# A change to a kernel

A Trainium2 kernel in raw Bass. Each change is traced through the code before it is run; then its result is given, and at the end why.

## The inputs

The reference program's inputs, by name, type and shape:

~~~text
x: float32 [16, 128, 512]
ctx_1024: float32 [16, 2048, 512]
L0_xattn_wq: float32 [512, 512]
L0_xattn_bq: float32 [512]
L0_xattn_wk: float32 [512, 512]
L0_xattn_bk: float32 [512]
L0_xattn_wv: float32 [512, 512]
L0_xattn_bv: float32 [512]
L0_xattn_wo: float32 [512, 512]
L0_xattn_bo: float32 [512]
L0_attn_in_proj_w: float32 [2048, 512]
L0_attn_conv_w: float32 [1024, 4]
L0_attn_conv_b: float32 [1024]
L0_attn_x_proj_w: float32 [64, 1024]
L0_attn_dt_proj_w: float32 [1024, 32]
L0_attn_dt_proj_b: float32 [1024]
L0_attn_A_log: float32 [1024, 16]
L0_attn_D: float32 [1024]
L0_attn_out_proj_w: float32 [512, 1024]
L0_attn_mlp_w1: float32 [2048, 512]
L0_attn_mlp_b1: float32 [2048]
L0_attn_mlp_w2: float32 [512, 2048]
L0_attn_mlp_b2: float32 [512]
L0_attn_norm1_w: float32 [512]
L0_ffn_cond: float32 [4, 2048, 256]
L0_ffn_mask: float32 [4, 2048]
L0_ffn_W_shared: float32 [512, 512]
L0_ffn_W_expert: float32 [512, 512]
L0_ffn_W_gate: float32 [512, 7]
L0_ffn_bias: float32 [512]
~~~

## The kernel

This version passes the check below. Parts that the changes do not touch are left out, as marked.

~~~python
from contextlib import ExitStack
import numpy as np
import concourse.bass as bass
from concourse import mybir
F32 = mybir.dt.float32
F32R = mybir.dt.float32r
ALU = mybir.AluOpType
ACT = mybir.ActivationFunctionType
AX = mybir.AxisListType
P = 128
LN_EPS = 1e-5
RMS_EPS = 1e-6
class Chain:
    def __init__(self, eng, sem):
        self.eng, self.sem, self.base, self.n = eng, sem, 0, 0
# ... lines 16 to 20 left out
        self.base, self.n = i * per_iteration + before, 0
    def leave(self, per_iteration, iterations, before):
        assert self.n == per_iteration, (self.n, per_iteration)
        self.base, self.n = 0, before + per_iteration * iterations
def cross_attention(nc, x, wq_t, bq, ctx_t, wk_t, wv_t, bk, bv, bo, q_dram, attn_dram, x_dram, heads, semaphores):
    batches, width, keys = ctx_t.shape
    chunks = width // P
# ... lines 28 to 43 left out
    group = 4
    q_steps = batches // group
    T = group * queries
    assert q_steps == 4 and x.shape == (batches, queries, width)
    with ExitStack() as ctx:
        def sb(name, shape, dt=F32):
            return ctx.enter_context(nc.sbuf_tensor(name, shape, dt))
        def sem(name):
            return semaphores.enter_context(nc.semaphore(name))
# ... lines 53 to 72 left out
        stats, moments = sb("q_stats", [P, group, 6]), sb("q_moments", [P, group, 2])
        rstd = sb("q_rstd", [P, group])
        bo_rows = sb("bo_rows", [P, width])
# ... lines 76 to 84 left out
        xn = prob_sums[:]
        scores = ctx.enter_context(nc.psum_tensor("scores", [P, BANKS, QW], F32))
        misc = scores[:, 0, :]
        turned_ps, q_ps = scores[:, 0:group, :], scores[:, group:group + 2, :]
# ... lines 89 to 91 left out
        wk_loaded, wv_loaded, bias_loaded = sem("a_wk_loaded"), sem("a_wv_loaded"), sem("a_bias_loaded")
# ... lines 93 to 102 left out
        summed, pv_done = sem("a_summed"), sem("pv_done")
# ... lines 104 to 109 left out
        xn_ready, turned = sem("q_xn_ready"), sem("q_turned")
# ... lines 111 to 117 stand in the diff
        q_v = q_dram.rearrange("(s b) p g t -> s p b g t", b=group)
# ... lines 119 to 126 left out
        def run_sync(sp):
# ... lines 128 to 138 left out
            for dst, src in ((bq_sb, bq), (bk_sb, bk), (bv_sb, bv)):
                sp.dma_start(dst[:], src).then_inc(bias_loaded, 16)
            sp.dma_start(v_sb[:, 0:chunks, :], wk_t.rearrange("(k p) o -> p k o", p=P)).then_inc(wk_loaded, 16)
# ... lines 142 to 148 stand in the diff
            sp.wait_ge(q_stored, 16)
# ... lines 150 to 186 left out
        def run_gpsimd(pool):
# ... lines 188 to 204 left out
            def add_bo(i):
                pool.wait_ge(x_tile_loaded, (i + 1) * 16)
                pool.tensor_tensor(x_tile, x_tile, bo_rows[:], ALU.add).then_inc(bo_added, 1)
            for i in range(q_steps):
# ... lines 209 to 215 stand in the diff
            with pool.Fori(1, batches) as i:
# ... lines 217 to 222 left out
        def run_scalar(act):
# ... lines 224 to 229 left out
            def take_queries(i, g):
                if g == 0 and i > 0:
                    act.wait_ge(q_stored, i * 16)
                act.wait_ge(product_ready, i * chunks + g + 1)
# ... lines 234 to 240 stand in the diff
                if i + 1 < q_steps:
# ... lines 242 to 277 left out
            def split_weights(n, loaded, hi, lo):
                dve.wait_ge(loaded, 16)
                raw = v_sb[:, n * chunks:(n + 1) * chunks, :]
                dve.tensor_copy(hi[:], raw).then_inc(weights_high, 1)
                dve.wait_ge(weights_high, n + 1)
                dve.tensor_tensor(lo[:], raw, hi[:].bitcast(F32), ALU.subtract).then_inc(weights_split, 1)
# ... lines 284 to 578 left out
def mamba(nc, x, attn_dram, wo_t, w_in_t, conv_w, conv_b, w_x_t, w_dt_t, dt_b, a_log, d_skip,
          w_out_t, norm_w, x1_dram, zm_dram, semaphores):
    batches, seq, width = x.shape
    inner = w_out_t.shape[0]
    taps = conv_w.shape[2]
    rank = w_dt_t.shape[0]
    states = a_log.shape[2]
    chunks, inner_chunks = width // P, inner // P
    group = 2
    steps = batches // group
    T = group * seq
    pairs = inner_chunks // 2
    SG = 2
    groups = states // SG
    units = groups * pairs
    rows = rank + 2 * states
# ... lines 595 to 601 left out
    POOL_LOW = (26, 31)
    POOL_DT_H0 = 30
    ACT_LOG1, ACT_SQUARES, ACT_XN, ACT_XN_T, ACT_SCALE, ACT_TAP, ACT_U = 1, 8, 7, 9, 13, (11, 12, 14, 16), 17
    ACT_Z, ACT_DBC, ACT_ABS, ACT_EXP = (18, 20, 26, 29), 19, (22, 25), (23, 28)
    ACT_ROUND, ACT_LOG0, ACT_GATE = (24, 30), 27, 4
# ... lines 607 to 613 stand in the diff
        def sb(name, shape, dt=F32):
            return ctx.enter_context(nc.sbuf_tensor(name, shape, dt))
        def psum(name, shape):
# ... lines 617 to 626 stand in the diff
        zeros = sb("b_zeros", [P, SG * 2 * group])
        stats, moments = sb("b_stats", [P, group, 6]), sb("b_moments", [P, group, 2])
        eps_ln, eps_rms = sb("b_eps_ln", [P, group]), sb("b_eps_rms", [P, group])
        minus_half = sb("b_minus_half", [P, group])
# ... lines 631 to 653 stand in the diff
        y_ps = psum("b_y", [P, 512])
        work = psum("b_work", [P, 3, 512])
# ... lines 656 to 664 left out
        z_product, z_taken = sem("b_z_product"), sem("b_z_taken")
        u_ready, gate_ready = sem("b_u_ready"), sem("b_gate_ready")
# ... lines 667 to 673 left out
        dt_ready, dt_u_ready = sem("b_dt_ready"), sem("b_dt_u_ready")
        decay_ready = sem("b_decay_ready")
        drive_ready = sem("b_drive_ready")
        scanned = sem("b_scanned")
        y_part, y_part_pool = sem("b_y_part"), sem("b_y_part_pool")
        summed = sem("b_summed")
        y_ready = sem("b_y_ready")
        out_ready, sum_ready = sem("b_out_ready"), sem("b_sum_ready")
# ... lines 682 to 687 left out
        x_v, x1_v, zm_v = (t.rearrange("(s b) t d -> s t b d", b=group) for t in (x, x1_dram, zm_dram))
# ... lines 689 to 704 left out
        def run_steps(eng, front, body, finish):
            front(0, 0)
            body(0, 0, True, False)
            for i in range(1, steps - 1):
# ... lines 709 to 715 stand in the diff
# ... lines 716 to 755 left out
            def body(i, par, first, last):
# ... lines 757 to 762 left out
                for g in range(groups - LATE_GROUPS, groups):
                    if not first:
                        wait_for_c_product(sp, i - 1, LAST_PAIR_AT + g)
# ... lines 766 to 771 stand in the diff
                if not last:
                    store_bc(j)
                    for g in range(groups - LATE_GROUPS):
# ... lines 775 to 787 stand in the diff
# ... lines 788 to 806 left out
            def weigh_out(t):
                pool.wait_ge(out_loaded, OUT_LOADED)
                pool.wait_ge(squared, (t + 1) * group)
                make_rstd(t, out_rstd, mean_sq[:], eps_rms, out_rstd_ready)
                pool.tensor_tensor(mix[:], mix[:], norm_sb[:].unsqueeze(1).to_broadcast([P, group, width]),
                                   ALU.mult).then_inc(weighted, 1)
# ... lines 813 to 838 left out
            def body(i, par, first, last):
                j = i + 1
                for m in range(units):
# ... lines 842 to 863 left out
                    if not last:
                        if m == POOL_RSTD:
                            norm_rstd(j)
                        if m in POOL_LOW:
                            rounding_error(j, POOL_LOW.index(m))
# ... lines 869 to 876 stand in the diff
                    act.wait_ge(sum_ready, t * group + b + 1)
                    act.activation(squares, mix[:, b, :], ACT.Square, scale=float(width) ** -0.5,
                                   accum_out=mean_sq[:, b:b + 1]).then_inc(squared, 1)
                    act.wait_ge(squared, t * group + b + 1)
            def scale_out(t):
                act.wait_ge(weighted, t + 1)
                for b in range(group):
                    ins = act.activation(mix[:, b, :], mix[:, b, :], ACT.Copy, scale=out_rstd[:, b:b + 1])
                ins.then_inc(zm_ready, 1)
# ... lines 886 to 905 left out
            def silu_u(j, par):
                for h in range(2):
                    act.wait_ge(x_taken, j * pairs + (h + 1) * (pairs // 2))
                    hc = slice(h * half, (h + 1) * half)
                    ins = act.activation(u[:, par, hc, :], u[:, par, hc, :], ACT.Silu)
# ... lines 911 to 921 stand in the diff
                    act.wait_ge(bc_stored, j * 16)
                act.copy(dt_low[0:rank, :], work[0:rank, 0, 0:T])
                act.copy(bc_rows[rank:rows, :], work[rank:rows, 0, 0:T]).then_inc(dbc_ready, 1)
# ... lines 925 to 963 left out
            def body(i, par, first, last):
                j = i + 1
                for m in range(units):
# ... lines 967 to 990 left out
                    else:
                        if m == ACT_SQUARES:
                            take_squares(i - 1)
# ... lines 994 to 999 stand in the diff
# ... lines 1000 to 1011 left out
                    if m in ACT_ROUND:
                        round_sum(j, ACT_ROUND.index(m))
                    if m == ACT_LOG0:
# ... lines 1015 to 1024 stand in the diff
            dve.sem_inc(y_ready, 1)
# ... lines 1026 to 1059 left out
            def end_pair(i, par, p):
# ... lines 1061 to 1068 stand in the diff
                if not last:
                    dve.wait_ge(dt_ready, t * 2 + 4)
                for b in range(group):
                    dve.wait_ge(out_ready, t * group + b + 1)
                    dve.tensor_tensor(mix[:, b, :], work[:, b, :], xn[:, par, b, :], ALU.add).then_inc(sum_ready, 1)
# ... lines 1074 to 1087 left out
            def body(i, par, first, last):
                j = i + 1
                chain.base, chain.n = (i + 1) * FRONT_LINKS, 0
                for m in range(units):
# ... lines 1092 to 1117 left out
                    if m in DVE_CONV:
# ... lines 1119 to 1128 stand in the diff
            pe.wait_ge(wo_loaded, WO_LOADED)
# ... lines 1130 to 1187 left out
            def project_out(i, par, p, last):
                pe.wait_ge(y_ready, i * pairs + p + 2)
                if p == 0:
                    pe.wait_ge(out_loaded, OUT_LOADED)
# ... lines 1192 to 1198 stand in the diff
            def front(j, par):
# ... lines 1200 to 1218 left out
            def body(i, par, first, last):
                j = i + 1
                for m in range(units):
# ... lines 1222 to 1235 left out
                    if not last:
# ... lines 1237 to 1246 left out
                        if m in PE_IN_Z:
# ... lines 1248 to 1258 stand in the diff
    chunks, hidden_chunks = width // P, hidden // P
    group = 2
    steps = batches // group
    T = group * P
    LOWEST = -3.4e38
    LAG = 3
    piece = 2
# ... lines 1266 to 1272 stand in the diff
            return ctx.enter_context(nc.sbuf_tensor(name, shape, dt))
# ... lines 1274 to 1317 stand in the diff
        h_hi_ready, h_lo_ready = sem("c_h_hi_ready"), sem("c_h_lo_ready")
# ... lines 1319 to 1324 left out
        w_s_loaded, w_s_high, w_s_split = sem("c_w_s_loaded"), sem("c_w_s_high"), sem("c_w_s_split")
        gate_ready, gate_taken = sem("c_gate_ready"), sem("c_gate_taken")
        logits_ready, exp_ready = sem("c_logits_ready"), sem("c_exp_ready")
# ... lines 1328 to 1366 stand in the diff
            def body(i, par, first, last):
                if first:
                    return
                if not last:
                    sp.wait_ge(mix_ready, i * group + group)
                    sp.dma_start(zm[:, 1 - par], zm_v[i + 1]).then_inc(zm_loaded, 16)
                sp.wait_ge(ffn_taken, i * group + 1)
                sp.dma_start(out_v[i - 1], out_sb[:]).then_inc(out_stored, 16)
                sp.wait_ge(out_stored, (i + 1) * 16)
                sp.dma_start(x1[:], x1_v[i]).then_inc(x1_loaded, 16)
            run_steps(sp, body)
# ... lines 1378 to 1386 stand in the diff
            pool.memset(minus_half[:], -0.5).then_inc(ready, 1)
            pool.memset(logits[:], LOWEST).then_inc(ready, 1)
# ... lines 1389 to 1403 stand in the diff
                pool.tensor_tensor(out[:], out[:], minus_half[:], ALU.pow).then_inc(done, 1)
            def body(t, par, first, last):
                pool.wait_ge(consts_loaded, CONSTS_LOADED)
# ... lines 1407 to 1412 stand in the diff
                make_rstd(t, rstd, moments[:, :, 1], eps_ln, rstd_ready)
# ... lines 1414 to 1421 stand in the diff
                    act.wait_ge(zm_turned, i * group + b + 1)
                    act.copy(zm_hi[:, :, b * P:(b + 1) * P],
                             turned_ps[:, b, :].rearrange("p (k t) -> p k t", t=P)).then_inc(zm_hi_ready, 1)
            def take_squares(t):
                for b in range(group):
                    act.wait_ge(mix_ready, t * group + b + 1 + group)
                    act.activation(squares, mix[:, b, :], ACT.Square, scale=float(width) ** -0.5,
                                   accum_out=mean_sq[:, b:b + 1]).then_inc(squared, 1)
                    act.wait_ge(squared, t * group + b + 1)
# ... lines 1431 to 1436 left out
            def exponentials(t):
                act.wait_ge(logits_ready, t + 1)
                for b in range(group):
                    ins = act.activation(exps[:, b, :], top[:, b, :], ACT.Exp, bias=neg_top[:, b:b + 1],
# ... lines 1441 to 1447 stand in the diff
                    act.wait_ge(h_lo_ready, i * hidden_chunks + m + 1)
# ... lines 1449 to 1454 stand in the diff
                    if m == ACT_XF:
# ... lines 1456 to 1460 left out
            run_steps(act, body)
# ... lines 1462 to 1488 stand in the diff
                    dve.wait_ge(zm_hi_ready, i * group + b + 1)
                    dve.tensor_tensor(zm_lo[:, :, cols], turned_ps[:, b, :].rearrange("p (k t) -> p k t", t=P),
                                      zm_hi[:, :, cols].bitcast(F32), ALU.subtract).then_inc(zm_lo_ready, 1)
# ... lines 1492 to 1551 left out
            def finish(t, b):
                dve.wait_ge(ffn_ready, t * group + b + 1)
                chain(dve.scalar_tensor_tensor(out_sb[:, b, :], experts_ps[:, 1, :], token_weight[:, b:b + 1],
# ... lines 1555 to 1571 stand in the diff
# ... lines 1572 to 1580 left out
                    if m == DVE_WEIGHTS:
# ... lines 1582 to 1592 stand in the diff
            take_gate(steps - 1)
# ... lines 1594 to 1601 stand in the diff
                if waits:
# ... lines 1603 to 1621 left out
# ... lines 1622 to 1627 stand in the diff
# ... lines 1628 to 1656 left out
            def expert(t, b):
                for k in range(chunks):
                    ins = pe.matmul(experts_ps[:, 1, :], xf_t[:, k, b * P:(b + 1) * P], w_e[:, k, :],
# ... lines 1660 to 1665 stand in the diff
                    if m >= LAG:
# ... lines 1667 to 1683 left out
            gate(steps - 1)
# ... lines 1685 to 1690 stand in the diff
# ... lines 1691 to 1693 left out
    x1_dram = nc.dram_tensor("x1_scratch", (batches, seq, width), F32).ap()
    zm_dram = nc.dram_tensor("zm_scratch", (batches, seq, width), F32).ap()
    with ExitStack() as semaphores:
        attention = cross_attention(nc, i["x"], i["xattn_wq"], i["xattn_bq"], i["ctx"], i["xattn_wk"], i["xattn_wv"],
                                    i["xattn_bk"], i["xattn_bv"], i["xattn_bo"], q_dram, attn_dram, x_dram, 16,
                                    semaphores)
# ... lines 1700 to 1728 stand in the diff
# ... lines 1729 to 1755 left out
~~~

## The check

Each version is built for the chip and then run in the instruction-level simulator with its race detector on. The run must end, and the outputs must be finite and agree with the reference within bounds. A version can fail by a data race, a semaphore race, a deadlock, NaN or inf, wrong values, a read of memory that it has not written, or a refusal by the build. The simulator fills memory that was never written with NaN and refuses most reads of bytes that still belong to an earlier tile. The race detector takes semaphore waits and drains, with what follows from them, as order. Queue order serves between TensorE's matmuls and transposes, except in the row-tile case below; on another engine it does not order a compute instruction's write after an earlier compute instruction's read, whatever the distance. It also counts as data races, when nothing orders them, two engines on one PSUM bank and 32-partition quadrant, reads included; two matmuls from different row tiles of one tiling mode into one bank and quadrant; and two Pool instructions in which different Q7 cores both read or both write the same 16 partitions, the cores being counted from each operand's start partition. A wait on an engine's compute instruction covers its earlier compute instructions. Most reads of SBUF or PSUM bytes last written under another tensor's name are refused, padding included.

## Change 1, to the kernel above

~~~diff
--- before.py
+++ after.py
@@ -111,7 +111,7 @@
         xn_hi_ready, xn_lo_ready = sem("q_xn_hi_ready"), sem("q_xn_lo_ready")
         product_ready, q_ready = sem("q_product_ready"), sem("q_ready")
         q_stored = sem("q_stored")
-        bo_loaded, x_tile_loaded = sem("a_bo_loaded"), sem("a_x_tile_loaded")
+        x_tile_loaded = sem("a_x_tile_loaded")
         bo_added, x_stored = sem("a_bo_added"), sem("a_x_stored")
         ctx_v = ctx_t.rearrange("b (k p) s -> b p k s", p=P)
         x_v = x.rearrange("(s b) t d -> s t b d", b=group)
@@ -142,7 +142,7 @@
             sp.dma_start(v_sb[:, chunks:2 * chunks, :], wv_t.rearrange("(k p) o -> p k o", p=P)
                          ).then_inc(wv_loaded, 16)
             load_x(2)
-            sp.dma_start(bo_rows[:], bo.partition_broadcast(P)).then_inc(bo_loaded, 16)
+            sp.dma_start(bo_rows[:], bo.partition_broadcast(P)).then_inc(bias_loaded, 16)
             sp.wait_ge(xn_ready, 1)
             load_x(3)
             store_queries(0)
@@ -209,7 +209,7 @@
                 make_rstd(i)
             low_part(0, 0)
             low_part(1, 1)
-            pool.wait_ge(bo_loaded, 16)
+            pool.wait_ge(bias_loaded, 4 * 16)
             add_bo(0)
             for s in range(2, blocks):
                 low_part(s, s % 2)
@@ -234,7 +234,7 @@
                 act.activation(q_out[:, :, g, :], q_ps[:, g % 2, :].rearrange("p (b t) -> p b t", t=P),
                                ACT.Identity, bias=bq_sb[:, g:g + 1]).then_inc(q_ready, 1)
             high_queries(0)
-            act.wait_ge(bias_loaded, 3 * 16)
+            act.wait_ge(bias_loaded, 4 * 16)
             for i in range(q_steps):
                 take_queries(i, 0)
                 take_queries(i, 1)
@@ -607,7 +607,7 @@
     ACT_FIRST_Z = (0, 1, 2)
     DVE_SUM, DVE_X1, DVE_CONV = 5, (2, 4), (11, 12, 13, 15)
     LATE_GROUPS = 3
-    POOL_C, POOL_C_LAST = (10, 11, 12, 16, 19), (9, 12, 17, 20, 25, 28)
+    POOL_C, POOL_C_LAST = (10, 11, 12, 16, 19), (9, 12, 26, 28)
     C_BEHIND = 2
     bc_dram = nc.dram_tensor("bc_scratch", (steps, 2 * states, T), F32).ap()
     with ExitStack() as ctx:
@@ -617,10 +617,7 @@
             return ctx.enter_context(nc.psum_tensor(name, shape, F32))
         def sem(name):
             return semaphores.enter_context(nc.semaphore(name))
-        wo = sb("b_wo", [P, chunks, width])
-        w_in = sb("b_w_in", [P, chunks, 2 * inner])
-        w_x = sb("b_w_x", [P, inner_chunks, rows])
-        w_dt = sb("b_w_dt", [rank + 1, inner])
+        xn = sb("b_xn", [P, 2, group, width])
         conv_w_sb, conv_b_sb = sb("b_conv_w", [P, inner_chunks, taps]), sb("b_conv_b", [P, inner_chunks])
         a_neg, d_sb = sb("b_a", [P, inner_chunks, states]), sb("b_d", [P, inner_chunks])
         ident = sb("b_ident", [P, P])
@@ -631,23 +628,27 @@
         wait_taker = sb("b_wait_taker", [P, 1])
         shift_ln = sb("b_shift_ln", [P, group])
         rstd, out_rstd, mean_sq = sb("b_rstd", [P, group]), sb("b_out_rstd", [P, group]), sb("b_mean_sq", [P, group])
+        wo = sb("b_wo", [P, chunks, width])
+        w_in = sb("b_w_in", [P, chunks, 2 * inner])
+        w_x = sb("b_w_x", [P, inner_chunks, rows])
+        w_dt = sb("b_w_dt", [rank + 1, inner])
         dt_low = sb("b_dt_low", [rank + 1, T])
         attn = sb("b_attn", [P, group, chunks, P])
         x1 = sb("b_x1", [P, group, width])
-        xn = sb("b_xn", [P, 2, group, width])
         xn_t = sb("b_xn_t", [P, chunks, T])
         u = sb("b_u", [P, 2, inner_chunks, T])
-        gate = sb("b_gate", [P, 2, inner_chunks, T])
-        bc_rows = sb("b_bc_rows", [rows, T])
+        gate_even = sb("b_gate_even", [P, inner_chunks, T])
         dt = sb("b_dt", [P, 2, inner_chunks, T])
         dt_u = sb("b_dt_u", [P, inner_chunks, T])
         bc = sb("b_bc", [P, groups, 2, SG, T])
         drive = sb("b_drive", [P, 4, SG, 2, T])
+        bc_rows = sb("b_bc_rows", [rows, T])
         mix = sb("b_mix", [P, group, width])
+        norm_sb = sb("b_norm", [P, width])
         spare = sb("b_spare", [P, group * width])
         d_diag = sb("b_d_diag", [P, inner_chunks, P])
         w_out = sb("b_w_out", [P, inner_chunks, width])
-        norm_sb = sb("b_norm", [P, width])
+        gate = (gate_even, sb("b_gate_odd", [P, inner_chunks, T]))
         e_neg = (x1[:].rearrange("p b d -> p (b d)"), mix[:].rearrange("p b d -> p (b d)"))
         e_round = (attn[:].rearrange("p b g t -> p (b g t)"), spare[:])
         squares = spare[:, 0:width]
@@ -709,7 +710,7 @@
                 body(i, i % 2, False, False)
             body(steps - 1, 1, False, True)
             finish()
-        def run_sync(sp, store_last, wait_for_scores):
+        def run_sync(sp, store_last, wait_for_scores, load_first):
             sp.sem_inc(zm_stored, 32)
             sp.dma_start(attn[:], attn_v[0]).then_inc(attn_loaded, 16)
             wo_v = wo_t.rearrange("(k p) o -> p k o", p=P)
@@ -766,6 +767,11 @@
                     load_bc(i, g)
                 if not last:
                     store_x1(j)
+                else:
+                    sp.wait_ge(dt_ready, i * 2 + 1)
+                    sp.wait_ge(z_product, steps * pairs)
+                    load_first(lambda unit: sp.wait_ge(scanned, i * units + unit + 1),
+                               lambda unit: sp.wait_ge(summed, i * units + unit + 1 + 4))
                 if not first:
                     sp.wait_ge(zm_ready, i)
                     sp.dma_start(zm_v[i - 1], mix[:]).then_inc(zm_stored, 16)
@@ -775,13 +781,16 @@
                         wait_for_c_product(sp, i, LAST_PAIR_AT + g)
                         load_bc(j, g)
             def finish():
+                sp.wait_ge(summed, steps * units + 4)
+            run_steps(sp, front, body, finish)
+            def store_last_zm():
                 sp.wait_ge(zm_ready, steps)
                 sp.dma_start(zm_v[steps - 1], mix[:]).then_inc(zm_stored, 16)
                 sp.wait_ge(x1_stored, 16 * steps)
                 sp.wait_ge(zm_stored, 16 * (steps + 2))
-            run_steps(sp, front, body, finish)
+            return store_last_zm
         WO_LOADED, X_HALF_LOADED, Z_HALF_LOADED, LOADED, OUT_LOADED = (16 * n for n in (2, 2 + chunks, chunks, 5, 2))
-        def run_gpsimd(pool):
+        def run_gpsimd(pool, in_last_step):
             pool.memset(ident[:], 0.0).then_inc(ready, 1)
             pool.wait_ge(ready, 1)
             pool.affine_select(out=ident[:], in_=ident[:], compare_op=ALU.not_equal, fill=1.0, base=0,
@@ -869,8 +878,11 @@
                         if m == POOL_DT_H0:
                             make_dt(j, 1 - par, 0)
                             make_dt_u(j, 1 - par, 0)
-            run_steps(pool, front, body, lambda: weigh_out(steps - 1))
-        def run_scalar(act):
+                    else:
+                        in_last_step(m)
+            run_steps(pool, front, body, lambda: None)
+            return lambda: weigh_out(steps - 1)
+        def run_scalar(act, in_last_step):
             act.wait_ge(ready, 7)
             def take_squares(t):
                 for b in range(group):
@@ -911,11 +923,11 @@
                 ins.then_inc(u_ready, 1)
             def take_z(j, par, n):
                 act.wait_ge(z_product, j * pairs + n + 1)
-                act.copy(gate[:, par, 2 * n:2 * n + 2, :],
+                act.copy(gate[par][:, 2 * n:2 * n + 2, :],
                          work[:, z_bank(n), :].rearrange("p (c t) -> p c t", t=T)).then_inc(z_taken, 1)
             def silu_gate(j, par):
                 act.wait_ge(z_taken, (j + 1) * pairs)
-                act.activation(gate[:, par], gate[:, par], ACT.Silu).then_inc(gate_ready, 1)
+                act.activation(gate[par][:], gate[par][:], ACT.Silu).then_inc(gate_ready, 1)
             def take_dbc(j, first):
                 act.wait_ge(dbc_product, j + 1)
                 if not first:
@@ -994,6 +1006,7 @@
                         if m == ACT_SCALE:
                             scale_out(i - 1)
                     if last:
+                        in_last_step(m)
                         continue
                     if m == ACT_XN:
                         layernorm(j, 1 - par)
@@ -1015,10 +1028,8 @@
                         log(j, 0)
                     if m in ACT_Z:
                         take_z(j, 1 - par, ACT_Z.index(m))
-            def finish():
-                take_squares(steps - 1)
-                scale_out(steps - 1)
-            run_steps(act, front, body, finish)
+            run_steps(act, front, body, lambda: None)
+            return lambda: take_squares(steps - 1), lambda: scale_out(steps - 1)
         FRONT_LINKS = group + pairs * (taps - 2)
         def run_vector(dve, divide_last):
             chain = Chain(dve, dve_order)
@@ -1061,8 +1072,8 @@
                 dve.wait_ge(summed, i * units + (p + 1) * groups + 4)
                 dve.wait_ge(gate_ready, i + 1)
                 pair = slice(2 * p, 2 * p + 2)
-                dve.tensor_tensor(gate[:, par, pair, :], y_ps[:].rearrange("p (c t) -> p c t", t=T),
-                                  gate[:, par, pair, :], ALU.mult).then_inc(y_ready, 1)
+                dve.tensor_tensor(gate[par][:, pair, :], y_ps[:].rearrange("p (c t) -> p c t", t=T),
+                                  gate[par][:, pair, :], ALU.mult).then_inc(y_ready, 1)
             def add_input(t, par, last):
                 dve.wait_ge(zm_stored, t * 16 + 32)
                 dve.wait_ge(xn_ready, t + 1)
@@ -1119,10 +1130,8 @@
                         convolve(j, 1 - par, DVE_CONV.index(m))
                 if not last:
                     assert chain.n == FRONT_LINKS, chain.n
-            def finish():
-                end_pair(steps - 1, 1, pairs - 1)
-                add_input(steps - 1, 1, True)
-            run_steps(dve, front, body, finish)
+            run_steps(dve, front, body, lambda: end_pair(steps - 1, 1, pairs - 1))
+            return lambda: add_input(steps - 1, 1, True)
         def run_tensor(pe, values_last, attention_done):
             pe.sem_inc(summed, 4)
             pe.wait_ge(ready, 7)
@@ -1192,7 +1201,7 @@
                     pe.wait_ge(t_taken, (i + (1 if last else 2)) * 2)
                 for b in range(group):
                     for c in (2 * p, 2 * p + 1):
-                        ins = pe.matmul(work[:, b, :], gate[:, par, c, b * P:(b + 1) * P], w_out[:, c, :],
+                        ins = pe.matmul(work[:, b, :], gate[par][:, c, b * P:(b + 1) * P], w_out[:, c, :],
                                         start=(c == 0), stop=(c == inner_chunks - 1))
                     if p == pairs - 1:
                         ins.then_inc(out_ready, 1)
@@ -1248,11 +1257,12 @@
                             project_in_z(j, PE_IN_Z.index(m) // 2, PE_IN_Z.index(m) % 2)
                     if m in PE_OUT:
                         project_out(i, par, PE_OUT.index(m), last)
-            def finish():
-                project_out(steps - 1, 1, pairs - 1, True)
-            run_steps(pe, front, body, finish)
+            run_steps(pe, front, body, lambda: None)
+            def sum_added(eng):
+                eng.wait_ge(sum_ready, steps * group)
+            return lambda: project_out(steps - 1, 1, pairs - 1, True), sum_added
         return run_sync, run_gpsimd, run_scalar, run_vector, run_tensor
-def feed_forward(nc, x1_dram, zm_dram, w1_t, b1, w2_t, b2, norm_w, w_gate, w_shared_t, w_expert_t, bias, out):
+def feed_forward(nc, x1_dram, zm_dram, w1_t, b1, w2_t, b2, norm_w, w_gate, w_shared_t, w_expert_t, bias, out, semaphores):
     batches, _, width = x1_dram.shape
     hidden = w2_t.shape[0]
     gates = w_gate.shape[1]
@@ -1266,7 +1276,8 @@
     pieces = hidden_chunks // piece
     assert gates == 7 and steps % 2 == 0
     PE_TURN, PE_GATE, PE_SHARED, PE_EXPERT = 6, 8, (9, 12), (11, 13)
-    ACT_SQUARES, ACT_XF, ACT_EXP = 1, 7, 10
+    ACT_SQUARES, ACT_XF, ACT_EXP, ACT_SCALE = 1, 7, 10, 2
+    ACT_HIGH, POOL_LOW, LATE = (8, 9, 10, 11, 12, 13, 14, 15), (14, 17, 20, 23), 25
     DVE_ADD, DVE_X2, DVE_XF, DVE_GATE, DVE_WEIGHTS, DVE_OUT = 0, 3, 5, 9, 11, (11, 14)
     with ExitStack() as ctx:
         def sb(name, shape, dt=F32):
@@ -1274,44 +1285,52 @@
         def psum(name, shape):
             return ctx.enter_context(nc.psum_tensor(name, shape, F32))
         def sem(name):
-            return ctx.enter_context(nc.semaphore(name))
-        w1_hi, w1_lo = sb("c_w1_hi", [P, chunks, hidden], F32R), sb("c_w1_lo", [P, chunks, hidden], F32R)
-        w2_hi, w2_lo = sb("c_w2_hi", [P, hidden_chunks, width], F32R), sb("c_w2_lo", [P, hidden_chunks, width], F32R)
-        w_s_hi, w_s_lo = sb("c_w_s_hi", [P, chunks, width], F32R), sb("c_w_s_lo", [P, chunks, width], F32R)
-        w_e = sb("c_w_e", [P, chunks, width])
+            return semaphores.enter_context(nc.semaphore(name))
+        mix = sb("c_mix", [P, group, width])
+        b2_sb, norm_sb, bias_sb = sb("c_b2", [P, width]), sb("c_norm", [P, width]), sb("c_bias", [P, width])
         w_g = sb("c_w_g", [P, chunks, gates])
-        b1_sb = sb("c_b1", [P, hidden_chunks])
-        b2_sb, norm_sb, bias_sb = sb("c_b2", [P, width]), sb("c_norm", [P, width]), sb("c_bias", [P, width])
+        mean_sq = sb("c_mean_sq", [P, group])
+        rms_rstd, rstd = sb("c_rms_rstd", [P, group]), sb("c_rstd", [P, group])
+        stats, moments = sb("c_stats", [P, group, 6]), sb("c_moments", [P, group, 2])
+        top = sb("c_top", [P, group, 8])
+        neg_top, exps, exp_sum = sb("c_neg_top", [P, group]), sb("c_exps", [P, group, 8]), sb("c_exp_sum", [P, group])
+        two, two_sum, token_weight = sb("c_two", [P, group, 2]), sb("c_two_sum", [P, group]), sb("c_tw", [P, group])
+        wait_taker = sb("c_wait_taker", [P, 1])
+        w1_hi = sb("c_w1_hi", [P, chunks, hidden], F32R)
+        with nc.sbuf_tensor("c_w1_raw", [P, chunks, hidden], F32) as w1_raw:
+            pass
+        w1_lo = sb("c_w1_lo", [P, chunks, hidden], F32R)
         ident = sb("c_ident", [P, P])
         eps_ln, eps_rms = sb("c_eps_ln", [P, group]), sb("c_eps_rms", [P, group])
         minus_half = sb("c_minus_half", [P, group])
-        wait_taker = sb("c_wait_taker", [P, 1])
+        logits, b1_sb = sb("c_logits", [P, group, 8]), sb("c_b1", [P, hidden_chunks])
         zm = sb("c_zm", [P, 2, group, width])
         zm_hi, zm_lo = sb("c_zm_hi", [P, chunks, T], F32R), sb("c_zm_lo", [P, chunks, T], F32R)
+        w2_hi = sb("c_w2_hi", [P, hidden_chunks, width], F32R)
+        with nc.sbuf_tensor("c_w2_raw", [P, hidden_chunks, width], F32) as w2_raw:
+            pass
+        w2_lo = sb("c_w2_lo", [P, hidden_chunks, width], F32R)
+        w_s_hi = sb("c_w_s_hi", [P, chunks, width], F32R)
+        with nc.sbuf_tensor("c_w_s_raw", [P, chunks, width], F32) as w_s_raw:
+            pass
+        w_s_lo = sb("c_w_s_lo", [P, chunks, width], F32R)
+        w_e = sb("c_w_e", [P, chunks, width])
         xf_t = sb("c_xf_t", [P, chunks, T])
         xf_hi, xf_lo = sb("c_xf_hi", [P, chunks, T], F32R), sb("c_xf_lo", [P, chunks, T], F32R)
         h, h_hi, h_lo = sb("c_h", [P, 4, T]), sb("c_h_hi", [P, 4, T], F32R), sb("c_h_lo", [P, 4, T], F32R)
-        mix = sb("c_mix", [P, group, width])
         xf = sb("c_xf", [P, group, width])
         out_sb = x1 = xf
-        squares, mean_sq = xf_t[:, 0:2, :].rearrange("p k t -> p (k t)"), sb("c_mean_sq", [P, group])
-        rms_rstd, rstd = sb("c_rms_rstd", [P, group]), sb("c_rstd", [P, group])
-        stats, moments = sb("c_stats", [P, group, 6]), sb("c_moments", [P, group, 2])
-        logits, top = sb("c_logits", [P, group, 8]), sb("c_top", [P, group, 8])
-        neg_top, exps, exp_sum = sb("c_neg_top", [P, group]), sb("c_exps", [P, group, 8]), sb("c_exp_sum", [P, group])
-        two, two_sum, token_weight = sb("c_two", [P, group, 2]), sb("c_two_sum", [P, group]), sb("c_tw", [P, group])
-        w1_raw = tuple(t.rearrange("p b (k o) -> p (b k) o", o=piece * P) for t in (mix[:], xf[:]))
-        w2_raw = (xf_t[:].rearrange("p (m k) t -> p m (k t)", m=piece), zm[:, 1])
-        w_s_raw = (mix[:], w2_raw[0])
+        squares = xf_t[:, 0:2, :].rearrange("p k t -> p (k t)")
+        acc = psum("c_acc", [P, group, 512])
+        experts_ps = psum("c_experts_ps", [P, 2, 512])
+        turned_ps = psum("c_turned_ps", [P, group, 512])
         ring = psum("c_ring", [P, 2, 512])
-        acc = psum("c_acc", [P, group, 512])
-        turned_ps = psum("c_turned_ps", [P, group, 512])
-        experts_ps = psum("c_experts_ps", [P, 2, 512])
         ready = sem("c_ready")
         zm_loaded, x1_loaded = sem("c_zm_loaded"), sem("c_x1_loaded")
         w1_loaded = (sem("c_w1_even_loaded"), sem("c_w1_odd_loaded"))
         w2_loaded = (sem("c_w2_even_loaded"), sem("c_w2_odd_loaded"))
         consts_loaded, experts_loaded = sem("c_consts_loaded"), sem("c_experts_loaded")
+        b1_loaded, w1_high = sem("c_b1_loaded"), sem("c_w1_high")
         w1_split, w2_high, w2_split = sem("c_w1_split"), sem("c_w2_high"), sem("c_w2_split")
         zm_turned, zm_hi_ready, zm_lo_ready = sem("c_zm_turned"), sem("c_zm_hi_ready"), sem("c_zm_lo_ready")
         h_product, h_ready = sem("c_h_product"), sem("c_h_ready")
@@ -1328,39 +1347,57 @@
         ffn_ready, ffn_taken = sem("c_ffn_ready"), sem("c_ffn_taken")
         out_stored = sem("c_out_stored")
         dve_order = sem("c_dve_order")
-        block = ctx.enter_context(nc.Block())
         x1_v, zm_v, out_v = (t.rearrange("(s b) t d -> s t b d", b=group) for t in (x1_dram, zm_dram, out))
         def run_steps(eng, body):
             body(0, 0, True, False)
             for i in range(1, steps - 1):
                 body(i, i % 2, False, False)
             body(steps - 1, 1, False, True)
-        @block.sync
-        def _(sp):
-            sp.sem_inc(out_stored, 16)
-            w1_v = w1_t.rearrange("(k p) o -> p k o", p=P)
-            w2_v = w2_t.rearrange("(m p) o -> p m o", p=P)
+        w1_v = w1_t.rearrange("(k p) o -> p k o", p=P)
+        w2_v = w2_t.rearrange("(m p) o -> p m o", p=P)
+        def piece_cols(n):
+            return slice(n * piece * P, (n + 1) * piece * P)
+        def piece_rows(n):
+            return slice(n * piece, (n + 1) * piece)
+        def load_w2(sp, n):
+            sp.dma_start(w2_raw[:, piece_rows(n), :], w2_v[:, piece_rows(n), :]).then_inc(w2_loaded[n % 2], 16)
+        def load_first(sp, wait_for_scan, wait_for_sum):
+            for n in range(pieces):
+                wait_for_scan(1 + n)
+                if n >= 2:
+                    sp.wait_ge(w1_loaded[n % 2], n // 2 * 16)
+                sp.dma_start(w1_raw[:, :, piece_cols(n)], w1_v[:, :, piece_cols(n)]).then_inc(w1_loaded[n % 2], 16)
+            wait_for_sum(LATE)
+            sp.dma_start(b1_sb[:], b1).then_inc(b1_loaded, 16)
             sp.dma_start(zm[:, 0], zm_v[0]).then_inc(zm_loaded, 16)
-            for n in range(pieces):
-                if n >= 2:
-                    sp.wait_ge(w1_split, n - 1)
-                sp.dma_start(w1_raw[n % 2], w1_v[:, :, n * piece * P:(n + 1) * piece * P]
-                             ).then_inc(w1_loaded[n % 2], 16)
-                if n >= 2:
-                    sp.wait_ge(w2_split, n - 1)
-                sp.dma_start(w2_raw[n % 2], w2_v[:, n * piece:(n + 1) * piece, :]).then_inc(w2_loaded[n % 2], 16)
-                if n == 1:
-                    for dst, src in ((b1_sb[:], b1), (b2_sb[:], b2.partition_broadcast(P)),
-                                     (norm_sb[:], norm_w.partition_broadcast(P)),
-                                     (bias_sb[:], bias.partition_broadcast(P))):
-                        sp.dma_start(dst, src).then_inc(consts_loaded, 16)
-            sp.wait_ge(w2_split, pieces)
-            w_s_v = w_shared_t.rearrange("(k p) o -> p k o", p=P)
-            for n in range(2):
-                sp.dma_start(w_s_raw[n], w_s_v[:, 2 * n:2 * n + 2, :]).then_inc(w_s_loaded, 16)
-            sp.dma_start(x1[:], x1_v[0]).then_inc(x1_loaded, 16)
             sp.wait_ge(zm_loaded, 16)
             sp.dma_start(zm[:, 1], zm_v[1]).then_inc(zm_loaded, 16)
+        def high_w1(act, m):
+            if m in ACT_HIGH:
+                n = ACT_HIGH.index(m)
+                act.wait_ge(w1_loaded[n % 2], (n // 2 + 1) * 16)
+                act.copy(w1_hi[:, :, piece_cols(n)], w1_raw[:, :, piece_cols(n)]).then_inc(w1_high, 1)
+        def low_w1(pool, n):
+            cols = piece_cols(n)
+            pool.wait_ge(w1_high, n + 1)
+            pool.tensor_tensor(w1_lo[:, :, cols], w1_raw[:, :, cols], w1_hi[:, :, cols].bitcast(F32),
+                               ALU.subtract).then_inc(w1_split, 1)
+        def first_low_w1(pool, m):
+            if m in POOL_LOW:
+                low_w1(pool, POOL_LOW.index(m))
+        def run_sync(sp, store_last_zm):
+            sp.sem_inc(out_stored, 16)
+            for n in range(2):
+                load_w2(sp, n)
+            for n in range(2, pieces):
+                sp.wait_ge(w2_split, n - 1)
+                load_w2(sp, n)
+            store_last_zm()
+            for dst, src in ((b2_sb[:], b2.partition_broadcast(P)), (norm_sb[:], norm_w.partition_broadcast(P)),
+                             (bias_sb[:], bias.partition_broadcast(P))):
+                sp.dma_start(dst, src).then_inc(consts_loaded, 16)
+            sp.dma_start(w_s_raw[:], w_shared_t.rearrange("(k p) o -> p k o", p=P)).then_inc(w_s_loaded, 16)
+            sp.dma_start(x1[:], x1_v[0]).then_inc(x1_loaded, 16)
             for dst, src in ((w_g[:], w_gate.rearrange("(k p) o -> p k o", p=P)),
                              (w_e[:], w_expert_t.rearrange("(k p) o -> p k o", p=P))):
                 sp.dma_start(dst, src).then_inc(experts_loaded, 16)
@@ -1378,9 +1415,8 @@
             sp.wait_ge(ffn_taken, steps * group + 1)
             sp.dma_start(out_v[steps - 1], out_sb[:]).then_inc(out_stored, 16)
             sp.wait_ge(out_stored, 16 * (steps + 1))
-        CONSTS_LOADED, EXPERTS_LOADED = 4 * 16, 2 * 16
-        @block.gpsimd
-        def _(pool):
+        CONSTS_LOADED, EXPERTS_LOADED = 3 * 16, 2 * 16
+        def run_gpsimd(pool, weigh_last):
             pool.memset(ident[:], 0.0).then_inc(ready, 1)
             pool.memset(eps_ln[:], LN_EPS).then_inc(ready, 1)
             pool.memset(eps_rms[:], RMS_EPS).then_inc(ready, 1)
@@ -1389,15 +1425,23 @@
             pool.wait_ge(ready, 5)
             pool.affine_select(out=ident[:], in_=ident[:], compare_op=ALU.not_equal, fill=1.0, base=0,
                                pattern=[[-1, P]], channel_multiplier=1).then_inc(ready, 1)
-            for n in range(pieces):
-                rows = slice(n * piece, (n + 1) * piece)
+            for n in range(len(POOL_LOW), pieces):
+                low_w1(pool, n)
+            def low_w2(n):
+                rows = piece_rows(n)
                 pool.wait_ge(w2_high, n + 1)
-                pool.tensor_tensor(w2_lo[:, rows, :], w2_raw[n % 2], w2_hi[:, rows, :].bitcast(F32),
+                pool.tensor_tensor(w2_lo[:, rows, :], w2_raw[:, rows, :], w2_hi[:, rows, :].bitcast(F32),
                                    ALU.subtract).then_inc(w2_split, 1)
-            pool.wait_ge(w_s_high, 2)
-            for n in range(2):
-                pool.tensor_tensor(w_s_lo[:, 2 * n:2 * n + 2, :], w_s_raw[n],
-                                   w_s_hi[:, 2 * n:2 * n + 2, :].bitcast(F32), ALU.subtract).then_inc(w_s_split, 1)
+            low_w2(0)
+            low_w2(1)
+            weigh_last()
+            for n in range(2, pieces):
+                low_w2(n)
+            def low_shared():
+                pool.wait_ge(w_s_high, 2)
+                for n in range(2):
+                    pool.tensor_tensor(w_s_lo[:, 2 * n:2 * n + 2, :], w_s_raw[:, 2 * n:2 * n + 2, :],
+                                       w_s_hi[:, 2 * n:2 * n + 2, :].bitcast(F32), ALU.subtract).then_inc(w_s_split, 1)
             def make_rstd(n, out, variance, eps, done):
                 pool.tensor_tensor(out[:], variance, eps[:], ALU.add).then_inc(done, 1)
                 pool.wait_ge(done, n * 2 + 1)
@@ -1407,6 +1451,8 @@
                 pool.wait_ge(zm_turned, (t + 1) * group)
                 pool.tensor_tensor(zm[:, par], zm[:, par], b2_sb[:].unsqueeze(1).to_broadcast([P, group, width]),
                                    ALU.add).then_inc(zm_biased, 1)
+                if first:
+                    low_shared()
                 pool.wait_ge(squared, (t + 1) * group)
                 make_rstd(t, rms_rstd, mean_sq[:], eps_rms, rms_ready)
                 pool.wait_ge(moments_ready, t + 1)
@@ -1414,8 +1460,7 @@
                 pool.wait_ge(xf_t_ready, (t + 1) * group)
                 pool.tensor_tensor(xf_lo[:], xf_t[:], xf_hi[:].bitcast(F32), ALU.subtract).then_inc(xf_lo_ready, 1)
             run_steps(pool, body)
-        @block.scalar
-        def _(act):
+        def run_scalar(act, take_last_squares, scale_last):
             act.sem_inc(h_ready, 2)
             def take_zm(i):
                 for b in range(group):
@@ -1441,7 +1486,8 @@
                                          accum_out=exp_sum[:, b:b + 1])
                 ins.then_inc(exp_ready, 1)
             take_zm(0)
-            act.wait_ge(consts_loaded, CONSTS_LOADED)
+            take_last_squares()
+            act.wait_ge(b1_loaded, 16)
             def body(i, par, first, last):
                 for m in range(hidden_chunks):
                     act.wait_ge(h_product, i * hidden_chunks + m + 1)
@@ -1449,6 +1495,8 @@
                     act.activation(h[:, m % 4, :], ring[:, m % 2, 0:T], ACT.Gelu,
                                    bias=b1_sb[:, m:m + 1]).then_inc(h_ready, 1)
                     if first:
+                        if m == ACT_SCALE:
+                            scale_last()
                         continue
                     if m == ACT_SQUARES:
                         take_squares(i - 1)
@@ -1462,27 +1510,20 @@
             take_squares(steps - 1)
             take_xf(steps - 1)
             exponentials(steps - 1)
-        @block.vector
-        def _(dve):
+        def run_vector(dve, add_last_input):
             chain = Chain(dve, dve_order)
             dve.sem_inc(h_lo_ready, 4)
             dve.sem_inc(mix_ready, group)
             dve.sem_inc(ffn_taken, 1)
             dve.wait_ge(ready, 6)
             TAIL_LINKS = group + 10
-            def split_weights(n):
-                cols, rows = slice(n * piece * P, (n + 1) * piece * P), slice(n * piece, (n + 1) * piece)
-                turn = (n // 2 + 1) * 16
-                dve.wait_ge(w1_loaded[n % 2], turn)
-                chain(dve.tensor_copy(w1_hi[:, :, cols], w1_raw[n % 2]))
-                dve.tensor_tensor(w1_lo[:, :, cols], w1_raw[n % 2], w1_hi[:, :, cols].bitcast(F32),
-                                  ALU.subtract).then_inc(w1_split, 1)
-                dve.wait_ge(w2_loaded[n % 2], turn)
-                dve.tensor_copy(w2_hi[:, rows, :], w2_raw[n % 2]).then_inc(w2_high, 1)
+            def high_w2(n):
+                dve.wait_ge(w2_loaded[n % 2], (n // 2 + 1) * 16)
+                dve.tensor_copy(w2_hi[:, piece_rows(n), :], w2_raw[:, piece_rows(n), :]).then_inc(w2_high, 1)
             def high_shared():
-                dve.wait_ge(w_s_loaded, 2 * 16)
+                dve.wait_ge(w_s_loaded, 16)
                 for n in range(2):
-                    dve.tensor_copy(w_s_hi[:, 2 * n:2 * n + 2, :], w_s_raw[n]).then_inc(w_s_high, 1)
+                    dve.tensor_copy(w_s_hi[:, 2 * n:2 * n + 2, :], w_s_raw[:, 2 * n:2 * n + 2, :]).then_inc(w_s_high, 1)
             def split_zm(i):
                 for b in range(group):
                     cols = slice(b * P, (b + 1) * P)
@@ -1555,17 +1596,18 @@
                                                mix[:, b, :], ALU.mult, ALU.add))
                 dve.tensor_tensor(out_sb[:, b, :], out_sb[:, b, :], experts_ps[:, 0, :], ALU.add
                                   ).then_inc(ffn_taken, 1)
+            split_zm(0)
+            add_last_input()
             for n in range(2):
-                split_weights(n)
-            split_zm(0)
+                high_w2(n)
             def body(i, par, first, last):
                 if not first:
-                    chain.base, chain.n = (i - 1) * TAIL_LINKS + pieces, 0
+                    chain.base, chain.n = (i - 1) * TAIL_LINKS, 0
                 for m in range(hidden_chunks):
                     split_h(i, m)
                     if first:
                         if m % piece == 0 and m // piece + 2 < pieces:
-                            split_weights(m // piece + 2)
+                            high_w2(m // piece + 2)
                         if m == hidden_chunks - 1:
                             high_shared()
                         continue
@@ -1582,11 +1624,11 @@
                         weigh(i - 1)
                     if m in DVE_OUT:
                         finish(i - 1, DVE_OUT.index(m))
-                assert chain.n == (pieces if first else TAIL_LINKS), chain.n
+                assert chain.n == (0 if first else TAIL_LINKS), chain.n
                 if not last:
                     split_zm(i + 1)
             run_steps(dve, body)
-            chain.base, chain.n = (steps - 1) * TAIL_LINKS + pieces, 0
+            chain.base, chain.n = (steps - 1) * TAIL_LINKS, 0
             add_mlp(steps - 1, 1)
             make_x2(steps - 1)
             make_xf(steps - 1)
@@ -1594,8 +1636,7 @@
             weigh(steps - 1)
             for b in range(group):
                 finish(steps - 1, b)
-        @block.tensor
-        def _(pe):
+        def run_tensor(pe, project_last_out, sum_added):
             pe.sem_inc(h_used, 4)
             pe.wait_ge(ready, 6)
             def turn_zm(i, par, waits):
@@ -1622,6 +1663,8 @@
             def second_product(i, m, first):
                 if m == 0:
                     pe.wait_ge(mix_ready, i * group + group)
+                    if first:
+                        sum_added(pe)
                 if first and m % piece == 0:
                     pe.wait_ge(w2_split, m // piece + 1)
                 pe.wait_ge(h_lo_ready, i * hidden_chunks + m + 1 + 4)
@@ -1660,6 +1703,7 @@
                                     start=(k == 0), stop=(k == chunks - 1))
                 ins.then_inc(ffn_ready, 1)
             turn_zm(0, 0, False)
+            project_last_out()
             def body(i, par, first, last):
                 for m in range(hidden_chunks):
                     first_product(i, m, first)
@@ -1685,6 +1729,8 @@
             for b in range(group):
                 shared(steps - 1, b)
                 expert(steps - 1, b)
+        early = load_first, first_low_w1, high_w1
+        return early, (run_sync, run_gpsimd, run_scalar, run_vector, run_tensor)
 def perceiver_layer(nc, i, out):
     batches, seq, width = i["x"].shape
     heads_shape = (batches, P, width // P, seq)
@@ -1700,29 +1746,36 @@
         state_space = mamba(nc, x_dram, attn_dram, i["xattn_wo"], i["in_proj_w"], i["conv_w"], i["conv_b"],
                             i["x_proj_w"], i["dt_proj_w"], i["dt_proj_b"], i["A_log"], i["D"], i["out_proj_w"],
                             i["norm1_w"], x1_dram, zm_dram, semaphores)
+        (load_first, first_low_w1, high_w1), mlp = feed_forward(
+            nc, x1_dram, zm_dram, i["mlp_w1"], i["mlp_b1"], i["mlp_w2"], i["mlp_b2"], i["norm1_w"], i["W_gate"],
+            i["W_shared"], i["W_expert"], i["bias"], out, semaphores)
         block = semaphores.enter_context(nc.Block())
         @block.sync
         def _(sp):
             store_last, wait_for_scores = attention[0](sp)
-            state_space[0](sp, store_last, wait_for_scores)
+            store_last_zm = state_space[0](sp, store_last, wait_for_scores,
+                                           lambda *waits: load_first(sp, *waits))
+            mlp[0](sp, store_last_zm)
         @block.gpsimd
         def _(pool):
             attention[1](pool)
-            state_space[1](pool)
+            weigh_last = state_space[1](pool, lambda m: first_low_w1(pool, m))
+            mlp[1](pool, weigh_last)
         @block.scalar
         def _(act):
             attention[2](act)
-            state_space[2](act)
+            take_last_squares, scale_last = state_space[2](act, lambda m: high_w1(act, m))
+            mlp[2](act, take_last_squares, scale_last)
         @block.vector
         def _(dve):
             divide_last = attention[3](dve)
-            state_space[3](dve, divide_last)
+            add_last_input = state_space[3](dve, divide_last)
+            mlp[3](dve, add_last_input)
         @block.tensor
         def _(pe):
             values_last, attention_done = attention[4](pe)
-            state_space[4](pe, values_last, attention_done)
-    feed_forward(nc, x1_dram, zm_dram, i["mlp_w1"], i["mlp_b1"], i["mlp_w2"], i["mlp_b2"], i["norm1_w"],
-                 i["W_gate"], i["W_shared"], i["W_expert"], i["bias"], out)
+            project_last_out, sum_added = state_space[4](pe, values_last, attention_done)
+            mlp[4](pe, project_last_out, sum_added)
 def kernel(**inputs):
     import concourse.bacc as bacc
     from concourse.bass_utils import run_bass_kernel_spmd
~~~

### Trace

1. Hunks in order.
- Attention: `bo_loaded` goes; the `bo_rows` DMA increments `bias_loaded`; Pool and ScalarE wait for `4 * 16`.
- Mamba: `POOL_C_LAST` shrinks to four units; SBUF is reordered, `gate` becomes two tensors, and `finish` parts become closures. SP gains `load_first`, Pool and ScalarE gain `in_last_step`.
- MLP: semaphores move to the shared stack, SBUF and PSUM are reordered, and `w1_raw`, `w2_raw`, `w_s_raw` alias the `lo` tensors. W1's split by ScalarE and Pool starts inside mamba's last step.
- `perceiver_layer`: one block now holds all three phases.

2. `bias_loaded`. Three DMAs plus `bo` give 64, and both printed waits ask for 64, so neither can pass on a partial mix. The `bo` DMA comes before SP's `wait_ge(xn_ready, 1)` and before `store_queries(0)`, so ScalarE's wait does not need its own later output. Any other wait on this semaphore is in omitted lines.

3. Sizes. The index tuples fit width 512, inner 1024, hidden 2048, T=256, 16 states, 32 units, pieces=8. MLP bytes per partition, with 32-byte rounding: mix 4096, constants 6144, `w_g` and smalls 640 give 10880; W1 65536 gives 76416; ident, eps, minus_half, logits, b1 736 give 77152; zm, zm_hi, zm_lo 16384 give 93536; W2 65536 gives 159072; W_s 16384, w_e 8192, xf_t 4096, xf_hi/lo 8192, h trio 12288, xf 4096 give 212320. The Trainium skill's SBUF page puts usable space near 208 KiB, 212992. It fits by about 500 bytes, and the set of full tensors is unchanged from before.

4. Mamba map on the same rounding: xn 0–8192, smalls to 9792, wo to 17984, w_in to 50752, w_x 52800, w_dt 56896, dt_low 57920, attn 62016, x1 66112, xn_t 70208, u 86592, gate_even 94784, dt 111168, dt_u 119360, bc 152128, drive 168512, bc_rows 169536, mix 173632, norm 175680, spare 179776, d_diag 183872, w_out 200256, gate_odd 208448.

5. Is `w1_raw` (43648–76416) loaded over live bytes? It covers w_in, w_x, w_dt, dt_low, attn, x1, xn_t and u parity 0 up to 76416. SP first waits `z_product >= steps * pairs`, which ends reads of w_in and xn_t. `dt_ready >= i * 2 + 1` ends half 0, whose `e_neg[0]` and `e_round[0]` are x1 and attn. Half 1 uses mix and spare, outside the range. The last step has parity 1, so u parity 0 belongs to the previous step; piece 1 is the first to touch it (69248–70272) and waits for scan unit 2 of the last step. The D product's exact place on TensorE is not printed, but the last z product comes late in that previous body.

6. `w1_hi` (10880–43648) lies in wo and w_in. ScalarE writes piece n at m=8+n after `w1_loaded`, hence after SP's z wait. Piece 0 waits even>=16, piece 1 odd>=16, piece 7 odd>=64; SP waits `n // 2 * 16` before its next on that semaphore, so two loads never share one unfinished count.

7. Does `w1_lo` over `w1_raw` refuse a read? `low_w1(n)` reads raw columns n and writes exactly those bytes. Piece n+1 still carries the name `w1_raw`. Pool waits `w1_high >= n + 1`, so ScalarE has read the raw piece. The same element map holds for W2 and W_s.

8. zm at 77152–85344 covers u parity 1 chunks 0 to 6, live in the last step. `wait_for_sum(25)` gives `summed >= i*32 + 30`, the sum of unit 25 given the initial 4, already in pair 3 (24–31). Chunk 6 is read by pair 3's D product; placed at the pair's start, it is covered. b1 shares this wait.

9. Are `zm_v[0]` and `zm_v[1]` in DRAM by then? DVE's `add_input` waits `zm_stored >= t * 16 + 32`; for t=steps-2 that covers stores through steps-3. It runs at m=5, before scan 8 that SP has waited for. Ordered, if steps is 8.

10. `w2_raw` and `w2_hi` (93536–159072) cover dt, dt_u, bc and drive. SP waits `summed >= steps * units + 4` before `load_w2`, so scans and C products have ended. DVE writes `w2_hi` after its own final `end_pair`.

11. Mamba tails. xn parity 1, eps, out_rstd and mean_sq lie under b2, norm and bias. Those loads follow `store_last_zm`, which waits `zm_ready` and the full `zm_stored`. Mamba's mix and norm lie under `w_s_raw` and `w_e`, also loaded after it. `h` (195936) overlaps w_out, but ScalarE waits `h_product`, which comes after `project_last_out` on TensorE.

12. PSUM. y and work are banks 0–3; acc is 0–1. The last out product uses work 0–1, banks 1–2, and DVE reads them. `sum_added(pe)` before the first acc matmul waits for both adds. turned_ps is banks 4–5; TensorE reaches `turn_zm(0)` only after the last sums, which follow the scans. Bank collision is closed for the printed tensors.

13. Deadlock? SP puts `load_first` before the store of zm steps-2; it needs scans and sum 25, and the next mix write lies outside the body. Later: `load_w2(4)` needs w2_split 3, then DVE `high_w2(2)` at m=0 after `split_h(0, 0)`. `weigh_last` needs squares, then DVE's add, then TensorE's projection, all before ScalarE's m=2 `scale_last`. Pool's `low_w2(0), (1)` need `high_w2(0), (1)`, which follow `add_last_input`. No edge returns to SP's store. `low_shared` waits for DVE at m=15, while w2 splits precede it.

14. Counts. Body 0 has no chain call left, so n==0; later bases start at 0. `CONSTS_LOADED` 48 matches three DMAs, `w_s_loaded` 16 matches one. All semaphores now coexist; the full total is not printed.

15. Forecast: no fault follows from printed lines. The riskiest access is the zm load over the live u parity 1, closed by `wait_for_sum(LATE)`; the residue is the unprinted D product position and any unprinted `bias_loaded` wait.

Verdict before the run: it passes the check (chance of passing: 75 in 100).

### Result

The version passed the check. It also gave the right result on a Trainium2 chip.

## Why change 1 passed

A near version failed with a data race:

~~~text
RaceCondition: Single-core race (core 0)
WRITE(c_h_lo) without proper synchronization with prior op READ(b_norm) which is Pool instruction #549, but this WRITE is only synchronized with Pool instructions through #545.
Prior Instruction I-1673 :  PL TensorTensor out=[dt.float32@b_mix_set:[[1024, 128], [1, 1024]]] in=[dt.float32@b_mix_set:[[1024, 128], [1, 1024]], dt.float32@b_norm_set:[[512, 128], [0, 2], [1, 512]]] op=AluOpType.mult  update:S[b_weighted]++1
[cut]
~~~

From that version to this one (the hunks that bear on the fault; 5 others are left out):

~~~diff
--- before.py
+++ after.py
@@ -645,9 +645,9 @@
         bc_rows = sb("b_bc_rows", [rows, T])
         mix = sb("b_mix", [P, group, width])
+        norm_sb = sb("b_norm", [P, width])
         spare = sb("b_spare", [P, group * width])
         d_diag = sb("b_d_diag", [P, inner_chunks, P])
         w_out = sb("b_w_out", [P, inner_chunks, width])
         gate = (gate_even, sb("b_gate_odd", [P, inner_chunks, T]))
-        norm_sb = sb("b_norm", [P, width])
         e_neg = (x1[:].rearrange("p b d -> p (b d)"), mix[:].rearrange("p b d -> p (b d)"))
         e_round = (attn[:].rearrange("p b g t -> p (b g t)"), spare[:])
~~~

The easiest place to break is the handover of late mamba bytes to MLP tensors. Pool's `weigh_out` now runs as `weigh_last`, after `low_w2(1)`, and reads `norm_sb` late.

In the near version `b_norm` came last, at about 206400–208448 by the trace's rounding. `c_h_lo` takes 204128–208224, so its slots 2 and 3 overlapped it. Slot 2 is written for m=2, after Gelu m=2. ScalarE calls `scale_last()`, whose `act.wait_ge(weighted, t + 1)` covers the Pool read, only after that Gelu. Nothing ordered the slot 2 write after the multiply, as the message says: Pool instruction #549, synchronized only through #545. The writer is likely DVE, as the write's own line is cut.

Now `norm_sb = sb("b_norm", [P, width])` stands after `mix`, at 173632–175680, under `w_s_raw` and `w_e`. SP loads both after `store_last_zm()`, whose `sp.wait_ge(zm_ready, steps)` follows `weighted`. `c_h_lo` now lies over `b_gate_odd`, last read by `project_last_out`, which precedes every `h_product` on TensorE.

The rule, from the stated check and the message: a write needs waits that reach the earlier read of the same bytes on another engine.

The trace in hindsight. The forecast was right. Step 11 decided it: it put mamba's norm under `w_s_raw` and `w_e`, both loaded after `store_last_zm`. It named `h` over `w_out` but did not walk `h_hi` and `h_lo` over `b_gate_odd`; the same `h_product` order covers them. Step 10 left out the tail of `gate_even`, 93536–94784, under `w2_hi`.



Steps 2, 8, 12 and 14 left doubts on unprinted lines: other `bias_loaded` waits, the D product's place, mamba's other PSUM tensors and the semaphore total. Step 9 also rests on left-out lines, for `add_input` at m=5. The pass settles these for the simulator, and the chip run gave the right result.

To carry over. When phases share SBUF by allocation order and a tail of the old phase is deferred into the new one, map each operand the tail still reads to the new tensor over its bytes. Check that the first write there waits, through whatever chain, for that read.
